# A change to a kernel

A Trainium2 kernel in raw Bass for eight cores. Each change is traced through the code before it is run; then its result is given, and at the end why.

## The inputs

From the reference program:

~~~python
kernel_name = 'mk_sandwich_d1_jaxref_1024_bdba94'
def setup_inputs(seed: int = 0):
    np.random.seed(seed)
    _w = jnp.asarray
    def _L0_attn_setup():
        import jax, jax.numpy as jnp
        import numpy as np
        B, S, H = (8, 2048, 1024)
        key = jax.random.key(seed)
        k1, k2, k3 = jax.random.split(key, 3)
        x = jax.random.normal(k1, (B, S, H), dtype=jnp.float32)
        W_qkv = jax.random.normal(k2, (3 * H, H), dtype=jnp.float32) / np.sqrt(H)
        W_out = jax.random.normal(k3, (H, H), dtype=jnp.float32) / np.sqrt(H)
        return {'x': x, 'W_qkv': W_qkv, 'W_out': W_out}
    _L0_attn_in = _L0_attn_setup()
    def _L0_ffn_setup():
        import jax, jax.numpy as jnp
        import numpy as np
        NUM_EXPERTS = 8
        TOP_K = 2
        key = jax.random.key(seed)
        ks = jax.random.split(key, 4)
        B, S, H, F = (4, 4096, 1024, 4096)
        x = jax.random.normal(ks[0], (B, S, H), dtype=jnp.float32)
        router_w = jax.random.normal(ks[1], (H, NUM_EXPERTS), dtype=jnp.float32) * 0.02
        w1 = jax.random.normal(ks[2], (H, F), dtype=jnp.float32) * 0.02
        b1 = jnp.zeros((F,), dtype=jnp.float32)
        w2 = jax.random.normal(ks[3], (F, H), dtype=jnp.float32) * 0.02
        b2 = jnp.zeros((H,), dtype=jnp.float32)
        return {'x': x, 'router_w': router_w, 'w1': w1, 'b1': b1, 'w2': w2, 'b2': b2}
    _L0_ffn_in = _L0_ffn_setup()
    _d = {
        "L0_attn_x": _L0_attn_in["x"],
        "L0_attn_W_qkv": _L0_attn_in["W_qkv"],
        "L0_attn_W_out": _L0_attn_in["W_out"],
        "L0_ffn_router_w": _L0_ffn_in["router_w"],
        "L0_ffn_w1": _L0_ffn_in["w1"],
        "L0_ffn_b1": _L0_ffn_in["b1"],
        "L0_ffn_w2": _L0_ffn_in["w2"],
        "L0_ffn_b2": _L0_ffn_in["b2"],
    }
    _x0 = _d["L0_attn_x"]
    _d["L0_attn_x"] = jax.random.normal(jax.random.fold_in(jax.random.key(seed), 1), (4, 4096, 1024), dtype=_x0.dtype)
    del _x0
    return _d
~~~

## The kernel

This version passes the check below.

~~~python
import numpy as np
import ml_dtypes
import concourse.bass as bass
import concourse.mybir as mybir
from concourse.bass_utils import run_bass_kernel_spmd
F32 = mybir.dt.float32
BF16 = mybir.dt.bfloat16
AF = mybir.ActivationFunctionType
ALU = mybir.AluOpType
AX = mybir.AxisListType.X
H = 1024
HC = 8
TQ = 2048
NQT = 16
NQG = 4
TKV = 4096
NKT = 32
FF = 4096
NFC = 32
NTP = 16
ENGINES = ("sync", "gpsimd", "vector", "scalar", "tensor")
SEM_OF = {"vector": "vS", "scalar": "sS", "tensor": "tS", "gpsimd": "gS"}
RING = {"sync": ("ySy", 16), "gpsimd": ("yGp", 24)}
SEM_NAMES = (["vS", "sS", "tS", "gS"]
             + [f"ySy{i}" for i in range(16)]
             + [f"yGp{i}" for i in range(24)])
class Queues:
    def __init__(self):
        self.items = {e: [] for e in ENGINES}
        self.count = {n: 0 for n in SEM_NAMES}
        self.issued = {"sync": 0, "gpsimd": 0}
    def put(self, eng, fn, after=(), sig=True):
        name = SEM_OF[eng] if sig else None
        if sig:
            self.count[name] += 1
        self.items[eng].append((tuple(t for t in after if t), fn, name, 1))
        return (name, self.count[name]) if sig else None
    def dma(self, eng, fn, after=()):
        base, size = RING[eng]
        k = self.issued[eng]
        self.issued[eng] += 1
        name = f"{base}{k % size}"
        turn = [(name, self.count[name])] if self.count[name] else []
        self.count[name] += 16
        self.items[eng].append((tuple(t for t in after if t) + tuple(turn),
                                fn, name, 16))
        return (name, self.count[name])
    def now(self, eng):
        n = SEM_OF[eng]
        return (n, self.count[n]) if self.count[n] else None
    def emit(self, block, sems):
        for eng in ENGINES:
            def body(e, items=self.items[eng]):
                seen = {}
                for after, fn, name, inc in items:
                    for s, v in after:
                        if v > seen.get(s, 0):
                            e.wait_ge(sems[s], v)
                            seen[s] = v
                    ins = fn(e)
                    if name is not None:
                        ins.then_inc(sems[name], inc)
            getattr(block, eng)(body)
def build_program():
    nc = bass.Bass("TRN2", target_bir_lowering=False)
    def dram(name, shape, dt, kind="ExternalInput"):
        return nc.dram_tensor(name, shape, dt, kind=kind).ap()
    xo = dram("xo", [TQ, H], F32)
    xr = dram("xr", [TQ, H], F32)
    wq = dram("wq", [H, H], F32)
    wk = dram("wk", [H, H], F32)
    wv = dram("wv", [H, H], F32)
    wo = dram("wo", [H, H], F32)
    w1 = dram("w1", [H, FF], F32)
    w2 = dram("w2", [FF, H], F32)
    b1r = dram("b1r", [128, 32], F32)
    b2t = dram("b2t", [128, H], F32)
    rwr = dram("rwr", [128, 64], F32)
    idb = dram("idb", [128, 128], BF16)
    y = dram("y", [TQ, H], F32, "ExternalOutput")
    qs = dram("qs", [NQT, 128, H], BF16, "Internal")
    x2s = dram("x2s", [NQT, 128, H], F32, "Internal")
    xns = dram("xns", [TQ, H], BF16, "Internal")
    Q = Queues()
    V = lambda fn, after=(), sig=True: Q.put("vector", fn, after, sig)
    A = lambda fn, after=(), sig=True: Q.put("scalar", fn, after, sig)
    G = lambda fn, after=(), sig=True: Q.put("gpsimd", fn, after, sig)
    DS = lambda o, i, after=(): Q.dma(
        "sync", lambda e, o=o, i=i: e.dma_start(o, i), after)
    DG = lambda o, i, after=(): Q.dma(
        "gpsimd", lambda e, o=o, i=i: e.dma_start(o, i), after)
    DT = lambda o, i, after=(): Q.dma(
        "sync", lambda e, o=o, i=i: e.dma_start_transpose(o, i), after)
    def MM(o, l, m, first, last, after=(), sig=False):
        return Q.put("tensor", lambda e, o=o, l=l, m=m, f=first, s=last:
                     e.matmul(o, l, m, start=f, stop=s), after, sig)
    def TP(o, i, after=(), sig=False):
        return Q.put("tensor", lambda e, o=o, i=i:
                     e.transpose(o, i, ident[:, :]), after, sig)
    KB = 1024
    arena = nc.alloc_sbuf_tensor("arena", [128, 212800], mybir.dt.uint8)
    base = nc.sbuf_base - 212800
    def at(name, cols, dt, off):
        return nc.alloc_sbuf_tensor_at(name, [128, cols], dt,
                                       offset=base + off)
    R1, R2 = 0, 64 * KB
    T1, T2, AM, BM = 128 * KB, 144 * KB, 160 * KB, 176 * KB
    ST, QT, SM = 192 * KB, 200 * KB, 204 * KB
    xnT = at("xnT", HC * TKV, BF16, R1)
    w1b = at("w1b", HC * FF, BF16, R1)
    xn = at("xn", NKT * H, BF16, R2)
    w2b = at("w2b", NFC * H, BF16, R2)
    wqb = at("wqb", HC * H, BF16, T1)
    wkb = at("wkb", HC * H, BF16, T2)
    wvb = at("wvb", HC * H, BF16, T1)
    wob = at("wob", HC * H, BF16, T2)
    am = at("am", HC * H, BF16, AM)
    bm = at("bm", HC * H, BF16, AM)
    qst = [at(f"qst{n}", 4 * H, BF16, o)
           for n, o in enumerate((ST, BM, BM + 8 * KB))]
    pb = [at(f"pb{p}", TKV, BF16, T1 + p * 8 * KB) for p in range(2)]
    pT = [at(f"pT{p}", NKT * 128, BF16, T2 + p * 8 * KB) for p in range(2)]
    xf = [at(f"xf{p}", H, F32, BM + p * 4 * KB) for p in range(3)]
    xnb = [at(f"xnb{p}", H, BF16, BM + 12 * KB + p * 2 * KB) for p in range(2)]
    ub = [at(f"ub{p}", H, BF16, ST + p * 2 * KB) for p in range(2)]
    uT = [at(f"uT{p}", H, BF16, ST + 4 * KB + p * 2 * KB) for p in range(2)]
    qt = [at(f"qt{p}", H, BF16, QT + p * 2 * KB) for p in range(2)]
    x2T = [at(f"x2T{p}", HC * 512, BF16, T1 + p * 8 * KB) for p in range(2)]
    h1 = [at("h1a", 16 * 512, BF16, T2), at("h1b", 16 * 512, BF16, AM)]
    x2r = [at(f"x2r{p}", H, F32, BM + p * 4 * KB) for p in range(2)]
    yt = [at(f"yt{p}", H, F32, BM + 8 * KB + p * 4 * KB) for p in range(2)]
    b2b = at("b2b", H, F32, ST)
    small = [SM]
    def sm(name, cols, dt=F32):
        t = at(name, cols, dt, small[0])
        small[0] += (cols * (4 if dt is F32 else 2) + 31) // 32 * 32
        assert small[0] <= 212800
        return t
    ident = sm("ident", 128, BF16)
    eps = sm("eps", 1)
    mhalf = sm("mhalf", 1)
    b1f = sm("b1f", 32)
    rwb = sm("rwb", 64, BF16)
    st = sm("st", 4 * 12)
    mva = sm("mva", 2 * NKT)
    rsa = sm("rsa", NKT)
    nma = sm("nma", NKT)
    nmx = sm("nmx", 8)
    lsm = sm("lsm", 8)
    esm = sm("esm", 8)
    cfs = sm("cfs", 8)
    lws = sm("lws", 8)
    nmi = sm("nmi", 2)
    lsu = sm("lsu", 2)
    lin = sm("lin", 2)
    st1 = sm("st1", 2 * 12)
    st2 = sm("st2", 2 * 12)
    mv1 = sm("mv1", 2 * 2)
    mv2 = sm("mv2", 2 * 2)
    rs1 = sm("rs1", 2)
    rs2 = sm("rs2", 2)
    nm1 = sm("nm1", 2)
    nm2 = sm("nm2", 2)
    rl = sm("rl", 32)
    rmx = sm("rmx", 4)
    rex = sm("rex", 32)
    rsu = sm("rsu", 4)
    rt8 = sm("rt8", 32)
    rw4 = sm("rw4", 8)
    sc = sm("sc", 2 * 4)
    s2 = sm("s2", 2 * 4)
    ve = sm("ve", 2)
    sr = sm("sr", 2)
    pAll = nc.alloc_psum_tensor("pAll", [128, 4096], F32)
    bank = [pAll[:, b * 512:(b + 1) * 512] for b in range(8)]
    pair = [pAll[:, b * 1024:(b + 1) * 1024] for b in range(4)]
    tbank = [pAll[:, b * 512:(b + 1) * 512].bitcast(BF16) for b in range(8)]
    t_eps = V(lambda e: e.memset(eps[:, :], 1e-5))
    t_mh = V(lambda e: e.memset(mhalf[:, :], -0.5))
    t_tab = A(lambda e: e.activation(rex[:, 0:1], eps[:, 0:1], AF.Ln),
              [t_eps])
    t_q, t_k, t_x = [], [[], []], []
    def fetch_x(t, after=()):
        src = xo if t < NQT else xr
        row = (t % NQT) * 128
        t_x.append(DG(xn[:, t * H:(t + 1) * H], src[row:row + 128, :], after))
    t_id = DS(ident[:, :], idb[:, :])
    t_b1 = DS(b1f[:, :], b1r[:, :])
    def fetch_k(c, half):
        row = slice(c * 128, (c + 1) * 128)
        k = slice(half * 512, (half + 1) * 512)
        t_k[half].append(DG(wkb[:, c * H + half * 512:c * H + half * 512 + 512],
                            wk[row, k]))
    for c in range(HC):
        t_q.append(DG(wqb[:, c * H:(c + 1) * H],
                      wq[c * 128:(c + 1) * 128, :]))
        fetch_k(c, c // 4)
        if c == 3:
            for n in range(4):
                fetch_k(n, 1)
    for c in range(4, HC):
        if c == 7:
            fetch_x(1)
        fetch_k(c, 0)
        if c == 4:
            fetch_x(0)
    for t in range(2, NQT):
        fetch_x(t)
    t_xT = [None] * NKT
    def keys(t):
        return xnT[:, t * H:(t + 1) * H].rearrange("p (c k) -> p c k", c=HC)
    def keys4(t, c, n=4):
        return xnT[:, t * H:(t + n) * H].rearrange(
            "p (t c k) -> p c t k", t=n, c=HC)[:, c]
    t_ln = [None] * NKT
    t_rs = {}
    units = [[t] for t in range(12)] + [[t, t + 1] for t in range(12, NKT, 2)]
    def columns(u, buf):
        t = units[u]
        return buf[:, t[0]:t[-1] + 1]
    def moments(u):
        t = units[u]
        return mva[:, 2 * t[0]:2 * t[-1] + 2].rearrange("p (t k) -> p t k",
                                                        k=2)
    def stats_x(u):
        agg = []
        for t in units[u]:
            s = (t % 4) * 12
            xt = xn[:, t * H:(t + 1) * H]
            a = V(lambda e, s=s, xt=xt: e.bn_stats(st[:, s:s + 6],
                                                   xt[:, 0:512]), [t_x[t]])
            b = V(lambda e, s=s, xt=xt: e.bn_stats(st[:, s + 6:s + 12],
                                                   xt[:, 512:1024]))
            agg.append(V(lambda e, s=s, t=t: e.bn_aggr(
                mva[:, 2 * t:2 * t + 2], st[:, s:s + 12]), [a, b]))
        mv, r = moments(u), columns(u, rsa)
        a = A(lambda e: e.activation(r, mv[:, :, 1], AF.Ln, bias=eps[:, 0:1]),
              agg + [t_eps])
        t_rs[u] = A(lambda e: e.activation(r, r, AF.Exp, scale=-0.5), [a])
    def apply_x(u):
        mv, r, m = moments(u), columns(u, rsa), columns(u, nma)
        a = V(lambda e: e.scalar_tensor_tensor(m, mv[:, :, 0], -1.0, r,
                                               ALU.mult, ALU.mult), [t_rs[u]])
        for t in units[u]:
            xt = xn[:, t * H:(t + 1) * H]
            t_ln[t] = V(lambda e, xt=xt, t=t: e.tensor_scalar(
                xt, xt, rsa[:, t:t + 1], nma[:, t:t + 1], ALU.mult, ALU.add),
                [a])
            if t >= NTP:
                t_xT[t] = DT(keys(t), xt, [t_ln[t]])
    units_done = [0]
    applied = [0]
    def norm_apply():
        if applied[0] < units_done[0]:
            apply_x(applied[0])
            applied[0] += 1
    def norm_next():
        u = units_done[0]
        stats_x(u)
        if applied[0] < u:
            norm_apply()
        units_done[0] += 1
    free = {}
    def transpose_x(t):
        b = 6 + t % 2
        for j in range(HC):
            tok = TP(tbank[b][:, j * 128:(j + 1) * 128],
                     xn[:, t * H + j * 128:t * H + (j + 1) * 128],
                     [t_ln[t], t_id, free[b]] if j == 0 else (), j == HC - 1)
        dst = keys(t)
        src = tbank[b].rearrange("p (c t) -> p c t", c=HC)
        t_xT[t] = free[b] = A(lambda e: e.copy(dst, src), [tok])
    t_am = [[None] * HC, [None] * HC]
    part = [at(f"part{i}", 512, F32, R2 + 32 * KB + i * 2 * KB)
            for i in range(HC)]
    rest = [at(f"rest{i}", 512, F32, R2 + 48 * KB + i * 2 * KB)
            for i in range(4)]
    t_part = [None] * HC
    def am_step(i, half, c, b, first, last, aft):
        return MM(bank[b], wqb[:, c * H + i * 128:c * H + (i + 1) * 128],
                  wkb[:, c * H + half * 512:c * H + (half + 1) * 512],
                  first, last, aft, last)
    def scaled(eng, o, b, tok):
        if eng == "act":
            return A(lambda e: e.mul(o, bank[b], 0.03125), [tok])
        return V(lambda e: e.tensor_scalar(o, bank[b], 0.03125, None,
                                           ALU.mult), [tok])
    def am_cols(i, half):
        return am[:, i * H + half * 512:i * H + (half + 1) * 512]
    for c in range(4):
        for i in range(HC):
            tok = am_step(i, 0, c, i, c == 0, c == 3,
                          [t_q[c], t_k[0][c]] if i == 0 else ())
            if c == 3:
                t_part[i] = free[i] = scaled("dve" if i % 2 else "act",
                                             part[i][:, :], i, tok)
    for rows in (range(4), range(4, HC)):
        for c in range(4):
            for i in rows:
                aft = [t_k[1][c]] if i == 0 else []
                if c == 0:
                    aft.append(free[i])
                am_step(i, 1, c, i, c == 0, False, aft)
    for c in range(4, HC):
        for i in range(HC):
            tok = am_step(i, 1, c, i, False, c == HC - 1,
                          [t_q[c], t_k[1][c]] if i == 0 else ())
            if c == HC - 1:
                t_am[1][i] = free[i] = scaled("dve" if i % 2 else "act",
                                              am_cols(i, 1), i, tok)
    norm_next()
    last_bank = (0, 1, 2, 3, 4, 5, 7, 6)
    t_last = [None] * HC
    def last_step(i, c):
        aft = [t_k[0][c]] if i == 0 else []
        if c == 4:
            aft.append(free[last_bank[i]])
        t_last[i] = am_step(i, 0, c, last_bank[i], c == 4, c == HC - 1, aft)
    def last_out(i):
        b, o, p = last_bank[i], am_cols(i, 0), part[i][:, :]
        if i % 2 == 0:
            t_am[0][i] = free[b] = V(lambda e: e.scalar_tensor_tensor(
                o, bank[b], 0.03125, p, ALU.mult, ALU.add),
                [t_last[i], t_part[i]])
        else:
            r = rest[i // 2][:, :]
            free[b] = scaled("act", r, b, t_last[i])
            t_am[0][i] = G(lambda e: e.tensor_tensor(o, r, p, ALU.add),
                           [free[b], t_part[i]])
    for c in range(4, 7):
        for i in range(7):
            last_step(i, c)
    norm_apply()
    transpose_x(0)
    norm_next()
    for i in range(7):
        last_step(i, 7)
        if i == 0:
            last_out(0)
            norm_apply()
    for c in range(4, HC):
        last_step(7, c)
    t_amm = t_last[7]
    for i in (1, 6, 3, 2, 5, 4, 7):
        last_out(i)
    t_v, t_o = [], []
    for c in range(0, HC, 2):
        t_v.append(DG(
            wvb[:, c * H:(c + 2) * H].rearrange("p (c o) -> p c o", c=2),
            wv[c * 128:(c + 2) * 128, :].rearrange("(c p) o -> p c o", p=128),
            [t_amm]))
        t_o.append(DG(
            wob[:, c * H:(c + 2) * H].rearrange("p (c o) -> p c o", c=2),
            wo[c * 128:(c + 2) * 128, :].rearrange("(c p) o -> p c o", p=128),
            [t_amm]))
    for t in range(NQT, NKT):
        fetch_x(t, t_am[0] if t == NQT else ())
    t_rw = DG(rwb[:, :], rwr[:, :])
    t_qt, t_s = {}, {}
    def load_q(i):
        t_qt[i] = DS(qt[i % 2][:, :], qs[i],
                     [t_qs[i], t_s.get((i - 2, 3))])
    t_qs = [None] * NQT
    rot = [0]
    def next_free():
        b = rot[0] % 6
        rot[0] += 1
        return b
    def q_part(g, j, b, t0, n):
        for i in range(HC):
            aft = []
            if i == 0:
                aft = t_xT[4 * g + t0:4 * g + t0 + n]
                if t0 == 0:
                    aft.append(free[b])
            if g == 0 and t0 == 0 and j % 4 == 0:
                aft.append(t_am[j // 4][i])
            tok = MM(bank[b][:, t0 * 128:(t0 + n) * 128],
                     am[:, i * H + j * 128:i * H + (j + 1) * 128],
                     keys4(4 * g + t0, i, n),
                     i == 0, i == HC - 1, aft, i == HC - 1)
        return tok
    def q_out(g, j, b, tok, toks):
        o = qst[g % 3][:, :].rearrange("p (k j t) -> p k j t", k=4,
                                       j=HC)[:, :, j]
        s = bank[b].rearrange("p (k t) -> p k t", k=4)
        war = t_qs[4 * (g - 3)] if g >= 3 else None
        free[b] = A(lambda e: e.copy(o, s), [tok, war])
        toks.append(free[b])
    t_qo = []
    def store_q(g):
        d = DS(qs[4 * g:4 * g + 4].rearrange("k p f -> p k f"),
               qst[g % 3][:, :].rearrange("p (k f) -> p k f", k=4), t_qo[g])
        for k in range(4):
            t_qs[4 * g + k] = d
    t_bm = []
    def form_b(n):
        hc, half = n // 2, n % 2
        b = next_free()
        for c in range(HC):
            aft = [free[b]] if c == 0 else []
            if n == 0:
                aft += [t_v[c // 2], t_o[c // 2]]
            tok = MM(bank[b], wvb[:, c * H + hc * 128:c * H + (hc + 1) * 128],
                     wob[:, c * H + half * 512:c * H + (half + 1) * 512],
                     c == 0, c == HC - 1, aft, c == HC - 1)
        o = bm[:, hc * H + half * 512:hc * H + (half + 1) * 512]
        free[b] = A(lambda e: e.copy(o, bank[b]), [tok])
        t_bm.append(free[b])
    norm_at = {1: (0, 2, 5, 7), 3: (6,)}
    for g in range(NQG):
        toks = []
        if g == 0:
            first = [(4, 0), (5, 1), (6, 3), (7, 2), (0, 4), (1, 5)]
            for j, b in first[:2]:
                q_part(0, j, b, 0, 1)
            transpose_x(1)
            for j, b in first[2:4]:
                q_part(0, j, b, 0, 1)
            norm_next()
            norm_next()
            norm_apply()
            for j, b in first[:4]:
                q_part(0, j, b, 1, 1)
            q_part(0, 0, 4, 0, 2)
            transpose_x(2)
            q_part(0, 1, 5, 0, 2)
            transpose_x(3)
            norm_next()
            for j, b in first:
                q_part(0, j, b, 2, 1)
            norm_next()
            done = []
            for n, (j, b) in enumerate(first):
                done.append((j, b, q_part(0, j, b, 3, 1)))
                if n == 1:
                    q_out(0, *done[0], toks)
                    q_out(0, *done[1], toks)
                    norm_next()
                    transpose_x(4)
            norm_next()
            transpose_x(5)
            for d in done[2:4]:
                q_out(0, *d, toks)
            done.append((2, 0, q_part(0, 2, 0, 0, 4)))
            transpose_x(6)
            norm_next()
            q_part(0, 3, 1, 0, 2)
            transpose_x(7)
            done.append((3, 1, q_part(0, 3, 1, 2, 2)))
            for d in done[4:]:
                q_out(0, *d, toks)
            norm_next()
            rot[0] = 2
        if g == 2:
            norm_apply()
        for j in range(HC if g else 0):
            if j in norm_at.get(g, ()):
                norm_next()
            b = next_free()
            q_out(g, j, b, q_part(g, j, b, 0, 4), toks)
            if g < 3 and j in (0, 2, 4, 6):
                transpose_x(4 * (g + 1) + j // 2)
        t_qo.append(toks)
        if g == 0:
            store_q(0)
        if g == 1:
            load_q(0)
            load_q(1)
    rot[0] = 2
    for n in range(16):
        if n in (1, 3, 6, 8, 11, 13, 15):
            norm_next()
        form_b(n)
    norm_apply()
    t_bmm = Q.now("tensor")
    for g in (3, 1, 2):
        store_q(g)
    t_xf = {}
    t_exp, t_cf, t_resc, t_pT = {}, {}, {}, {}
    t_rows = []
    t_ctx, t_ub, t_uT, t_out = {}, {}, {}, {}
    t_x2, t_x2s, t_xnb, t_xns = {}, {}, {}, {}
    t_rstd = {}
    pair_free = {p: [free[2 * p], free[2 * p + 1]] for p in range(4)}
    out_free = []
    def load_x(i):
        t_xf[i] = DG(xf[i % 3][:, :], xo[i * 128:(i + 1) * 128, :],
                     [t_x2s.get(i - 3), t_xnb.get(i - 3), t_qs[4], t_qs[8]])
    def scores(i, c, pr=None):
        p = i % 2
        wide = i == NQT - 1 and c == 2
        if pr is None:
            pr = 3 if wide else c % 2
        aft = [t_qt[i]] + (out_free if wide else pair_free[pr])
        if i == 0:
            aft = aft + t_xT[8 * c:8 * c + 8]
        for j in range(HC):
            for hf in range(2):
                k = c * 1024 + hf * 512
                tok = MM(bank[2 * pr + hf], qt[p][:, j * 128:(j + 1) * 128],
                         keys4(k // 128, j),
                         j == 0, j == HC - 1,
                         aft if j == 0 and hf == 0 else (),
                         j == HC - 1 and hf == 1)
        t_s[(i, c)] = tok
        n = nmx[:, p * 4 + c:p * 4 + c + 1]
        mx = V(lambda e: e.tensor_reduce(n, pair[pr], AX, ALU.max,
                                         negate=True),
               [tok, t_cf.get(i - 2)])
        o = pb[p][:, c * 1024:(c + 1) * 1024]
        l = lsm[:, p * 4 + c:p * 4 + c + 1]
        t_exp[(i, c)] = A(
            lambda e: e.activation(o, pair[pr], AF.Exp, bias=n, accum_out=l),
            [mx, t_bmm, t_cf.get(i - 2), t_pT.get(i - 2)])
        pair_free[pr] = [t_exp[(i, c)]]
        if wide:
            out_free[:] = [t_exp[(i, c)]]
    def softmax_tail(i):
        p = i % 2
        sl = slice(p * 4, p * 4 + 4)
        nm_, l_, e_, c_, w_ = (x[:, sl] for x in (nmx, lsm, esm, cfs, lws))
        mi, su, li = (x[:, p:p + 1] for x in (nmi, lsu, lin))
        a = V(lambda e: e.tensor_reduce(mi, nm_, AX, ALU.min),
              [t_exp[(i, 3)]])
        a = A(lambda e: e.activation(e_, nm_, AF.Exp, bias=mi, scale=-1.0),
              [a])
        a = V(lambda e: e.tensor_tensor(w_, e_, l_, ALU.mult), [a])
        a = V(lambda e: e.reduce_sum(su, w_, axis=AX), [a])
        a = V(lambda e: e.reciprocal(li, su), [a])
        t_cf[i] = V(lambda e: e.tensor_scalar(c_, e_, li, None, ALU.mult),
                    [a])
    def rescale(i):
        p = i % 2
        t_resc[i] = []
        for c in range(4):
            o = pb[p][:, c * 1024:(c + 1) * 1024]
            t_resc[i].append(V(lambda e, o=o, c=c: e.tensor_scalar(
                o, o, cfs[:, p * 4 + c:p * 4 + c + 1], None, ALU.mult),
                [t_cf[i]]))
    def transpose_p(i):
        p = i % 2
        t_pT[i] = DT(pT[p][:, :].rearrange("p (b q) -> p b q", q=128),
                     pb[p][:, :], t_resc[i] + [t_ctx.get(i - 2), t_bmm])
    def context(i):
        p = i % 2
        for kb in range(NKT):
            for hf in range(2):
                aft = []
                if hf == 0 and kb == 0:
                    aft = [t_pT[i], t_ub.get(i - 1)]
                    if i == 0:
                        aft += pair_free[2]
                tok = MM(bank[4 + hf], pT[p][:, kb * 128:(kb + 1) * 128],
                         xn[:, kb * H + hf * 512:kb * H + (hf + 1) * 512],
                         kb == 0, kb == NKT - 1, aft,
                         hf == 1 and (kb == NKT - 1 or
                                      i == NQT - 1 and kb % 4 == 3))
                if i == NQT - 1 and hf == 1 and kb % 4 == 3:
                    t_rows.append(tok)
        t_ctx[i] = tok
    def copy_u(i):
        o = ub[i % 2][:, :]
        t_ub[i] = A(lambda e: e.copy(o, pair[2]),
                    [t_ctx[i], t_uT.get(i - 2), t_qs[NQT - 1]])
    def transpose_u(i):
        p = i % 2
        t_uT[i] = DT(uT[p][:, :].rearrange("p (b q) -> p b q", q=128),
                     ub[p][:, :], [t_ub[i], t_out.get(i - 2)])
    def out_proj(i):
        p = i % 2
        for j in range(HC):
            for hf in range(2):
                aft = []
                if j == 0 and hf == 0:
                    aft = [t_uT[i]] + out_free
                    if i == 0:
                        aft += t_bm
                tok = MM(bank[6 + hf], uT[p][:, j * 128:(j + 1) * 128],
                         bm[:, j * H + hf * 512:j * H + (hf + 1) * 512],
                         j == 0, j == HC - 1, aft, j == HC - 1 and hf == 1)
        t_out[i] = tok
    def rstd_gp(i, mv, r, after):
        p = i % 2
        a = V(lambda e: e.tensor_scalar(ve[:, p:p + 1],
                                        mv[:, 2 * p + 1:2 * p + 2], 1e-5,
                                        None, ALU.add), after)
        return G(lambda e: e.tensor_tensor(r, ve[:, p:p + 1], mhalf[:, :],
                                           ALU.pow), [a, t_mh])
    def norm_small(i, src, stt, mv, rs, nm, after):
        p = i % 2
        s = p * 12
        a = V(lambda e: e.bn_stats(stt[:, s:s + 6], src[:, 0:512]), after)
        b = V(lambda e: e.bn_stats(stt[:, s + 6:s + 12], src[:, 512:1024]))
        a = V(lambda e: e.bn_aggr(mv[:, 2 * p:2 * p + 2], stt[:, s:s + 12]),
              [a, b])
        r = rs[:, p:p + 1]
        if i >= NQT - 3:
            a = rstd_gp(i, mv, r, [a])
        else:
            a = A(lambda e: e.activation(r, mv[:, 2 * p + 1:2 * p + 2], AF.Ln,
                                         bias=eps[:, 0:1]), [a])
            a = A(lambda e: e.activation(r, r, AF.Exp, scale=-0.5), [a])
        return V(lambda e: e.scalar_tensor_tensor(
            nm[:, p:p + 1], mv[:, 2 * p:2 * p + 1], -1.0, r,
            ALU.mult, ALU.mult), [a])
    def finish_a(i):
        p = i % 2
        x = xf[i % 3][:, :]
        a = norm_small(i, pair[3], st1, mv1, rs1, nm1, [t_out[i]])
        if i >= NQT - 3:
            a = V(lambda e: e.tensor_scalar(x, x, nm1[:, p:p + 1], None,
                                            ALU.add), [a, t_xf[i]])
        else:
            a = A(lambda e: e.activation(x, x, AF.Identity,
                                         bias=nm1[:, p:p + 1]),
                  [a, t_xf[i]])
        t_x2[i] = V(lambda e: e.scalar_tensor_tensor(
            x, pair[3], rs1[:, p:p + 1], x, ALU.mult, ALU.add), [a])
        out_free[:] = [t_x2[i]]
        t_x2s[i] = DG(x2s[i], x, [t_x2[i]])
    def finish_b(i):
        p = i % 2
        x = xf[i % 3][:, :]
        o = xnb[p][:, :]
        a = norm_small(i, x, st2, mv2, rs2, nm2, [t_x2[i]])
        if i >= NQT - 3:
            t_xnb[i] = V(lambda e: e.tensor_scalar(
                o, x, rs2[:, p:p + 1], nm2[:, p:p + 1], ALU.mult, ALU.add),
                [a, t_xns.get(i - 2)])
        else:
            t_xnb[i] = A(lambda e: e.activation(
                o, x, AF.Identity, bias=nm2[:, p:p + 1],
                scale=rs2[:, p:p + 1]), [a, t_xns.get(i - 2)])
        t_xns[i] = DG(xns[i * 128:(i + 1) * 128, :], o, [t_xnb[i]])
    t_x2T, t_w1, t_w2, t_f1 = {}, [], [], {}
    def load_x2T(g):
        war = [t_pT[NQT - 2 + g]] + t_w2[5:6] if g < 2 else [t_f1[(g - 2, NFC - 1)]]
        t_x2T[g] = DT(x2T[g % 2][:, :].rearrange("p (c t) -> p c t", t=512),
                      xns[g * 512:(g + 1) * 512, :],
                      [t_xns[4 * g + k] for k in range(4)] + war)
    def load_w1(n, after):
        t_w1.append(DG(
            w1b[:, n * 4096:(n + 1) * 4096].rearrange(
                "p (c f) -> p c f", c=HC),
            w1[:, n * 512:(n + 1) * 512].rearrange("(c p) f -> p c f", p=128),
            [t_s[(NQT - 1, n // 2)], after]))
    def load_w2():
        for n in range(8):
            t_w2.append(DG(
                w2b[:, n * 4 * H:(n + 1) * 4 * H].rearrange(
                    "p (c o) -> p c o", c=4),
                w2[n * 512:(n + 1) * 512, :].rearrange("(c p) o -> p c o",
                                                       p=128),
                [t_rows[n]]))
    load_x(0)
    load_x(1)
    scores(0, 0, 0)
    scores(0, 1, 1)
    scores(0, 2, 3)
    scores(1, 0, 2)
    scores(0, 3, 0)
    load_q(2)
    load_x(2)
    softmax_tail(0)
    rescale(0)
    transpose_p(0)
    scores(1, 1, 1)
    scores(1, 2, 3)
    scores(1, 3, 2)
    out_free[:] = pair_free[3]
    softmax_tail(1)
    rescale(1)
    scores(2, 0)
    scores(2, 1)
    context(0)
    transpose_p(1)
    for i in range(1, NQT - 3):
        copy_u(i - 1)
        transpose_u(i - 1)
        if i > 1:
            scores(i + 1, 0)
            scores(i + 1, 1)
        scores(i + 1, 2)
        if i == 1:
            scores(i + 1, 3)
        out_proj(i - 1)
        finish_a(i - 1)
        if i > 1:
            scores(i + 1, 3)
        load_q(i + 2)
        finish_b(i - 1)
        load_x(i + 2)
        softmax_tail(i + 1)
        rescale(i + 1)
        context(i)
        transpose_p(i + 1)
    t_h1, t_f2, t_y, t_ys, t_x2r, t_s2 = ({} for _ in range(6))
    f_free = {}
    o_free = {}
    t_b2 = None
    slot = [0]
    def next_bank():
        b = slot[0] % 4
        slot[0] += 1
        return b
    def ffn1(g, fc):
        b = next_bank()
        aft = [f_free[b], t_w1[fc // 4], t_x2T[g]]
        for j in range(HC):
            f = fc // 4 * 4096 + j * 512 + fc % 4 * 128
            tok = MM(bank[b], w1b[:, f:f + 128],
                     x2T[g % 2][:, j * 512:(j + 1) * 512],
                     j == 0, j == HC - 1, aft if j == 0 else (), j == HC - 1)
        t_f1[(g, fc)] = tok
        return lambda: gelu(g, fc, b, tok)
    def gelu(g, fc, b, tok):
        o = h1[fc // 16][:, (fc % 16) * 512:(fc % 16 + 1) * 512]
        war = []
        if g == 0:
            war = [t_ctx[NQT - 2] if fc < 8 else t_ctx[NQT - 1]
                   if fc < 16 else t_out[NQT - 1]]
        f_free[b] = t_h1[(g, fc)] = A(
            lambda e: e.activation(o, bank[b], AF.Gelu_apprx_tanh,
                                   bias=b1f[:, fc:fc + 1]),
            [tok, t_b1] + war)
    def router(g):
        q = g % 2
        b = next_bank()
        for k in range(4):
            for j in range(HC):
                tok = MM(bank[b][:, k * 8:(k + 1) * 8],
                         x2T[q][:, j * 512 + k * 128:j * 512 + (k + 1) * 128],
                         rwb[:, j * 8:(j + 1) * 8], j == 0, j == HC - 1,
                         [f_free[b], t_rw] if k == 0 and j == 0 else (),
                         k == 3 and j == HC - 1)
        v4 = lambda x: x.rearrange("p (t k) -> p t k", k=8)
        wide = lambda x: x.unsqueeze(2).to_broadcast([128, 4, 8])
        lg, ex = v4(rl[:, :]), v4(rex[:, :])
        a = V(lambda e: e.tensor_reduce(rmx[:, :], v4(bank[b][:, 0:32]), AX,
                                        ALU.max), [tok, t_s2.get(g - 1)])
        a = V(lambda e: e.tensor_tensor(lg, v4(bank[b][:, 0:32]),
                                        wide(rmx[:, :]), ALU.subtract), [a])
        f_free[b] = a
        a = A(lambda e: e.activation(rex[:, :], rl[:, :], AF.Exp),
              [a, t_tab])
        a = V(lambda e: e.tensor_reduce(rsu[:, :], ex, AX, ALU.add), [a])
        a = V(lambda e: e.reciprocal(rsu[:, :], rsu[:, :]), [a])
        a = V(lambda e: e.tensor_tensor(lg, ex, wide(rsu[:, :]), ALU.mult),
              [a])
        tops = []
        for k in range(4):
            tops.append(V(lambda e, k=k: e.max(rt8[:, k * 8:(k + 1) * 8],
                                               rl[:, k * 8:(k + 1) * 8]), [a]))
        t8 = v4(rt8[:, :])
        a = V(lambda e: e.tensor_tensor(rsu[:, :], t8[:, :, 0], t8[:, :, 1],
                                        ALU.add), tops)
        a = V(lambda e: e.reciprocal(rsu[:, :], rsu[:, :]), [a])
        a0 = V(lambda e: e.tensor_tensor(rw4[:, 0:4], t8[:, :, 0], rsu[:, :],
                                         ALU.mult), [a])
        a1 = V(lambda e: e.tensor_tensor(rw4[:, 4:8], t8[:, :, 1], rsu[:, :],
                                         ALU.mult), [a])
        s = sc[:, q * 4:(q + 1) * 4]
        z = s2[:, q * 4:(q + 1) * 4]
        a = V(lambda e: e.tensor_tensor(s, rw4[:, 0:4], rw4[:, 4:8], ALU.add),
              [a0, a1])
        t_s2[g] = V(lambda e: e.tensor_tensor(z, s, s, ALU.mult), [a])
    def ffn2_part(g, k, pr, fc, hf):
        aft = [t_h1[(g, fc)]]
        if g == 0:
            aft.append(t_w2[fc // 4])
        if fc == 0:
            aft.append(o_free.get(pr))
            if pr < 2:
                aft += [f_free[2 * pr], f_free[2 * pr + 1]]
        l = h1[fc // 16][:, (fc % 16) * 512 + k * 128:
                         (fc % 16) * 512 + (k + 1) * 128]
        return MM(bank[2 * pr + hf], l,
                  w2b[:, fc * H + hf * 512:fc * H + (hf + 1) * 512],
                  fc == 0, fc == NFC - 1, aft, fc == NFC - 1)
    def ffn2(g, ks, fcs=range(NFC)):
        for fc in fcs:
            for k in ks:
                pr = pair_of(g, k)
                for hf in range(2):
                    t_f2[(4 * g + k, hf)] = ffn2_part(g, k, pr, fc, hf)
    def pair_of(g, k):
        return k if g == 0 else 2 + k % 2
    def ffn2_last(cuts, banks):
        pieces = []
        for c0, c1, b in zip(cuts[:-1], cuts[1:], banks):
            o = bank[b][:, 0:c1 - c0]
            for fc in range(NFC):
                f = (fc % 16) * 512 + 384
                tok = MM(o, h1[fc // 16][:, f:f + 128],
                         w2b[:, fc * H + c0:fc * H + c1],
                         fc == 0, fc == NFC - 1,
                         [t_h1[(3, fc)], o_free[b // 2]], fc == NFC - 1)
            pieces.append((slice(c0, c1), o, tok))
        return pieces
    def load_x2r(t):
        war = [t_y.get(t - 2)]
        if t < 2:
            war += [t_x2s[13 + x] for x in range(3)] + [t_xnb[15]]
        t_x2r[t] = DG(x2r[t % 2][:, :], x2s[t], war + [t_x2s[t]])
    def finish_y(g, k, pr, pieces=None):
        t = 4 * g + k
        p = t % 2
        x, o = x2r[p], yt[p]
        sd, s, w = st1, p * 12, 512
        if pieces:
            sd, s, w = st, 0, 256
        parts = pieces or [(slice(0, 1024), pair[pr], t_f2[(t, 1)])]
        war = [t_x2s[15], t_xns[15], t_xns[14]] if t < 2 else t_ys[t - 2]
        st_done = []
        for c, acc, done in parts:
            a = V(lambda e, c=c, acc=acc: e.tensor_tensor(
                o[:, c], acc, b2b[:, c], ALU.add), [done, t_b2] + war)
            for h in range(c.start // w, c.stop // w):
                st_done.append(V(lambda e, h=h: e.bn_stats(
                    sd[:, s + 6 * h:s + 6 * h + 6],
                    o[:, h * w:(h + 1) * w]), [a]))
        o_free[pr] = a
        if pr < 2:
            f_free[2 * pr] = f_free[2 * pr + 1] = a
        a = V(lambda e: e.bn_aggr(mv1[:, 2 * p:2 * p + 2],
                                  sd[:, s:s + 6 * H // w]), st_done)
        a0 = a
        mean, var = mv1[:, 2 * p:2 * p + 1], mv1[:, 2 * p + 1:2 * p + 2]
        q = (g % 2) * 4 + k
        v_, r_, n_ = (x_[:, p:p + 1] for x_ in (ve, sr, nm1))
        a = V(lambda e: e.tensor_scalar(v_, var, s2[:, q:q + 1], 1e-5,
                                        ALU.mult, ALU.add), [a, t_s2[g]])
        a = G(lambda e: e.tensor_tensor(rs1[:, p:p + 1], v_, mhalf[:, :],
                                        ALU.pow), [a, t_mh])
        centred = []
        if pieces:
            centred = [V(lambda e, c=c: e.tensor_scalar(
                o[:, c], o[:, c], mean, None, ALU.subtract), [a0])
                for c in (slice(0, 512), slice(512, 1024))]
        a = V(lambda e: e.tensor_scalar(r_, rs1[:, p:p + 1], sc[:, q:q + 1],
                                        None, ALU.mult), [a])
        if not centred:
            t_n = V(lambda e: e.scalar_tensor_tensor(
                n_, mean, -1.0, r_, ALU.mult, ALU.mult), [a])
            a = A(lambda e: e.activation(x[:, :], x[:, :], AF.Identity,
                                         bias=n_), [t_n, t_x2r[t]])
        t_ys[t] = []
        for c, acc, done in parts:
            t_y[t] = V(lambda e, c=c: e.scalar_tensor_tensor(
                o[:, c], o[:, c], r_, x[:, c], ALU.mult, ALU.add),
                [a, t_x2r[t]] + centred)
            t_ys[t].append(DS(y[t * 128:(t + 1) * 128, c], o[:, c],
                              [t_y[t]]))
    e = NQT - 1
    copy_u(e - 3)
    transpose_u(e - 3)
    load_q(e)
    for c in range(4):
        scores(e - 1, c)
    softmax_tail(e - 1)
    rescale(e - 1)
    transpose_p(e - 1)
    load_x2T(0)
    for c in range(4):
        scores(e, c)
    f_free = {b: t_exp[(e, 3)] for b in range(4)}
    softmax_tail(e)
    rescale(e)
    context(e - 2)
    copy_u(e - 2)
    transpose_u(e - 2)
    transpose_p(e)
    for n in range(2):
        load_w1(n, t_pT[e - 1])
    out_proj(e - 3)
    finish_a(e - 3)
    finish_b(e - 3)
    for n in range(2, 8):
        load_w1(n, t_pT[e])
    context(e - 1)
    copy_u(e - 1)
    transpose_u(e - 1)
    out_proj(e - 2)
    finish_a(e - 2)
    finish_b(e - 2)
    load_x(e)
    for fc in range(6):
        ffn1(0, fc)()
    context(NQT - 1)
    load_w2()
    copy_u(NQT - 1)
    transpose_u(NQT - 1)
    out_proj(NQT - 2)
    finish_a(NQT - 2)
    finish_b(NQT - 2)
    for fc in range(6, 16):
        ffn1(0, fc)()
    held = [ffn1(0, fc) for fc in (16, 17, 18)]
    out_proj(NQT - 1)
    for h in held:
        h()
    finish_a(NQT - 1)
    finish_b(NQT - 1)
    t_b2 = DS(b2b[:, :], b2t[:, :], [t_out[NQT - 1], t_uT[NQT - 1]])
    o_free = {2: t_ub[NQT - 1], 3: t_x2[NQT - 1]}
    for g in range(4):
        if g + 1 < 4:
            load_x2T(g + 1)
        when = 29 if g == 0 else 22
        for fc in range(19 if g == 0 else 0, when):
            ffn1(g, fc)()
            if g == 1 and fc in (3, 7):
                finish_y(0, 2 + fc // 4, 2 + fc // 4)
        router(g)
        for fc in range(when, NFC):
            ffn1(g, fc)()
        load_x2r(4 * g)
        load_x2r(4 * g + 1)
        if g == 0:
            ffn2(0, (2, 3, 0, 1), range(24))
            for k in range(4):
                ffn2(0, (k,), range(24, NFC))
            for k in range(2):
                finish_y(0, k, k)
                load_x2r(k + 2)
            continue
        for k in range(4):
            pr = pair_of(g, k)
            if g == 3 and k == 3:
                finish_y(g, k, pr, ffn2_last((0, 512, 768, 1024), (6, 7, 4)))
            else:
                ffn2(g, (k,))
                finish_y(g, k, pr)
            if k < 2:
                load_x2r(4 * g + k + 2)
    ends = [(n, v) for n, v in Q.count.items() if n[0] == "y" and v]
    Q.put("sync", lambda e: e.nop(), ends, sig=False)
    sems = {n: nc.alloc_semaphore(n) for n in SEM_NAMES}
    with nc.Block("init") as b0:
        for n, eng in enumerate(ENGINES):
            def clear(e, own=SEM_NAMES[n::len(ENGINES)]):
                for s in own:
                    e.sem_clear(sems[s])
            getattr(b0, eng)(clear)
    with nc.Block() as block:
        Q.emit(block, sems)
    return nc
def _prep_inputs(L0_attn_x, L0_attn_W_qkv, L0_attn_W_out, L0_ffn_router_w,
                 L0_ffn_w1, L0_ffn_b1, L0_ffn_w2, L0_ffn_b2):
    f32 = np.float32
    x = np.ascontiguousarray(np.asarray(L0_attn_x, dtype=f32))
    Wqkv = np.asarray(L0_attn_W_qkv, dtype=f32)
    Wout = np.asarray(L0_attn_W_out, dtype=f32)
    rw = np.asarray(L0_ffn_router_w, dtype=f32)
    w1 = np.ascontiguousarray(np.asarray(L0_ffn_w1, dtype=f32))
    w2 = np.ascontiguousarray(np.asarray(L0_ffn_w2, dtype=f32))
    b1 = np.asarray(L0_ffn_b1, dtype=f32)
    b2 = np.asarray(L0_ffn_b2, dtype=f32)
    wq_ = np.ascontiguousarray(Wqkv[0::3, :])
    wk_ = np.ascontiguousarray(Wqkv[1::3, :])
    wv_ = np.ascontiguousarray(Wqkv[2::3, :])
    wo_ = np.ascontiguousarray(Wout.T)
    b1r = np.ascontiguousarray(b1.reshape(32, 128).T)
    b2t = np.ascontiguousarray(np.broadcast_to(b2, (128, H)))
    rwr = np.ascontiguousarray(rw.reshape(8, 128, 8).transpose(1, 0, 2)
                               .reshape(128, 64))
    idb = np.eye(128, dtype=ml_dtypes.bfloat16)
    shared = dict(wq=wq_, wk=wk_, wv=wv_, wo=wo_, w1=w1, w2=w2,
                  b1r=b1r, b2t=b2t, rwr=rwr, idb=idb)
    in_maps = []
    for c in range(8):
        b, h = c // 2, c % 2
        m = dict(shared)
        m["xo"] = np.ascontiguousarray(x[b, h * TQ:(h + 1) * TQ, :])
        m["xr"] = np.ascontiguousarray(x[b, (1 - h) * TQ:(2 - h) * TQ, :])
        in_maps.append(m)
    return in_maps
def kernel(L0_attn_x, L0_attn_W_qkv, L0_attn_W_out, L0_ffn_router_w,
           L0_ffn_w1, L0_ffn_b1, L0_ffn_w2, L0_ffn_b2):
    in_maps = _prep_inputs(L0_attn_x, L0_attn_W_qkv, L0_attn_W_out,
                           L0_ffn_router_w, L0_ffn_w1, L0_ffn_b1,
                           L0_ffn_w2, L0_ffn_b2)
    nc = build_program()
    res = run_bass_kernel_spmd(nc, in_maps, core_ids=list(range(8)))
    out = np.empty((4, 4096, 1024), dtype=np.float32)
    for c in range(8):
        b, h = c // 2, c % 2
        out[b, h * TQ:(h + 1) * TQ, :] = res.results[c]["y"]
    return out
~~~

## The check

Each version is built for the chip and then run in the instruction-level simulator with its race detector on. The run must end, and the outputs must be finite and agree with the reference within bounds. A version can fail by a data race, a semaphore race, a deadlock, NaN or inf, wrong values, a read of memory that it has not written, or a refusal by the build. The simulator fills memory that was never written with NaN and refuses most reads of bytes that still belong to an earlier tile.

## Change 1, to the kernel above

~~~diff
--- before.py
+++ after.py
@@ -171,6 +171,7 @@
     s2 = sm("s2", 2 * 4)
     ve = sm("ve", 2)
     sr = sm("sr", 2)
+    lnw = sm("lnw", 1)
     pAll = nc.alloc_psum_tensor("pAll", [128, 4096], F32)
     bank = [pAll[:, b * 512:(b + 1) * 512] for b in range(8)]
     pair = [pAll[:, b * 1024:(b + 1) * 1024] for b in range(4)]
@@ -261,20 +262,30 @@
             norm_apply()
         units_done[0] += 1
     free = {}
-    def transpose_x(t):
+    t_half = {}
+    def transpose_x(t, halves=False):
         b = 6 + t % 2
+        toks = []
         for j in range(HC):
             tok = TP(tbank[b][:, j * 128:(j + 1) * 128],
                      xn[:, t * H + j * 128:t * H + (j + 1) * 128],
-                     [t_ln[t], t_id, free[b]] if j == 0 else (), j == HC - 1)
+                     [t_ln[t], t_id, free[b]] if j == 0 else (),
+                     j == HC - 1 or halves and j == 3)
+            toks.append(tok)
         dst = keys(t)
         src = tbank[b].rearrange("p (c t) -> p c t", c=HC)
-        t_xT[t] = free[b] = A(lambda e: e.copy(dst, src), [tok])
+        if halves:
+            t_half[t] = A(lambda e: e.copy(dst[:, 0:4], src[:, 0:4]),
+                          [toks[3]])
+            t_xT[t] = free[b] = A(lambda e: e.copy(dst[:, 4:8], src[:, 4:8]),
+                                  [tok])
+        else:
+            t_xT[t] = free[b] = A(lambda e: e.copy(dst, src), [tok])
     t_am = [[None] * HC, [None] * HC]
     part = [at(f"part{i}", 512, F32, R2 + 32 * KB + i * 2 * KB)
             for i in range(HC)]
     rest = [at(f"rest{i}", 512, F32, R2 + 48 * KB + i * 2 * KB)
-            for i in range(4)]
+            for i in range(5)]
     t_part = [None] * HC
     def am_step(i, half, c, b, first, last, aft):
         return MM(bank[b], wqb[:, c * H + i * 128:c * H + (i + 1) * 128],
@@ -318,12 +329,12 @@
         t_last[i] = am_step(i, 0, c, last_bank[i], c == 4, c == HC - 1, aft)
     def last_out(i):
         b, o, p = last_bank[i], am_cols(i, 0), part[i][:, :]
-        if i % 2 == 0:
+        if i in (0, 2, 6):
             t_am[0][i] = free[b] = V(lambda e: e.scalar_tensor_tensor(
                 o, bank[b], 0.03125, p, ALU.mult, ALU.add),
                 [t_last[i], t_part[i]])
         else:
-            r = rest[i // 2][:, :]
+            r = rest[i // 2 if i % 2 else 4][:, :]
             free[b] = scaled("act", r, b, t_last[i])
             t_am[0][i] = G(lambda e: e.tensor_tensor(o, r, p, ALU.add),
                            [free[b], t_part[i]])
@@ -369,10 +380,13 @@
     def q_part(g, j, b, t0, n):
         for i in range(HC):
             aft = []
+            rows = range(4 * g + t0, 4 * g + t0 + n)
             if i == 0:
-                aft = t_xT[4 * g + t0:4 * g + t0 + n]
+                aft = [t_half.get(t, t_xT[t]) for t in rows]
                 if t0 == 0:
                     aft.append(free[b])
+            elif i == 4:
+                aft = [t_xT[t] for t in rows if t in t_half]
             if g == 0 and t0 == 0 and j % 4 == 0:
                 aft.append(t_am[j // 4][i])
             tok = MM(bank[b][:, t0 * 128:(t0 + n) * 128],
@@ -414,7 +428,7 @@
             first = [(4, 0), (5, 1), (6, 3), (7, 2), (0, 4), (1, 5)]
             for j, b in first[:2]:
                 q_part(0, j, b, 0, 1)
-            transpose_x(1)
+            transpose_x(1, True)
             for j, b in first[2:4]:
                 q_part(0, j, b, 0, 1)
             norm_next()
@@ -446,7 +460,7 @@
             transpose_x(6)
             norm_next()
             q_part(0, 3, 1, 0, 2)
-            transpose_x(7)
+            transpose_x(7, True)
             done.append((3, 1, q_part(0, 3, 1, 2, 2)))
             for d in done[4:]:
                 q_out(0, *d, toks)
@@ -786,16 +800,22 @@
                     t_f2[(4 * g + k, hf)] = ffn2_part(g, k, pr, fc, hf)
     def pair_of(g, k):
         return k if g == 0 else 2 + k % 2
+    t_bias = {}
+    def put_bias(cuts, banks, n):
+        c0, c1, b = cuts[n], cuts[n + 1], banks[n]
+        t_bias[n] = V(lambda e: e.tensor_copy(bank[b][:, 0:c1 - c0],
+                                              b2b[:, c0:c1]),
+                      [t_b2, o_free[b // 2]])
     def ffn2_last(cuts, banks):
         pieces = []
-        for c0, c1, b in zip(cuts[:-1], cuts[1:], banks):
+        for n, (c0, c1, b) in enumerate(zip(cuts[:-1], cuts[1:], banks)):
             o = bank[b][:, 0:c1 - c0]
             for fc in range(NFC):
                 f = (fc % 16) * 512 + 384
                 tok = MM(o, h1[fc // 16][:, f:f + 128],
                          w2b[:, fc * H + c0:fc * H + c1],
-                         fc == 0, fc == NFC - 1,
-                         [t_h1[(3, fc)], o_free[b // 2]], fc == NFC - 1)
+                         False, fc == NFC - 1,
+                         [t_h1[(3, fc)], t_bias[n]], fc == NFC - 1)
             pieces.append((slice(c0, c1), o, tok))
         return pieces
     def load_x2r(t):
@@ -814,12 +834,16 @@
         war = [t_x2s[15], t_xns[15], t_xns[14]] if t < 2 else t_ys[t - 2]
         st_done = []
         for c, acc, done in parts:
-            a = V(lambda e, c=c, acc=acc: e.tensor_tensor(
-                o[:, c], acc, b2b[:, c], ALU.add), [done, t_b2] + war)
-            for h in range(c.start // w, c.stop // w):
-                st_done.append(V(lambda e, h=h: e.bn_stats(
-                    sd[:, s + 6 * h:s + 6 * h + 6],
-                    o[:, h * w:(h + 1) * w]), [a]))
+            if pieces:
+                src, a = acc, done
+            else:
+                src = o[:, c]
+                a = V(lambda e, src=src, acc=acc, c=c: e.tensor_tensor(
+                    src, acc, b2b[:, c], ALU.add), [done, t_b2] + war)
+            for h in range(0, c.stop - c.start, w):
+                n = s + 6 * ((c.start + h) // w)
+                st_done.append(V(lambda e, n=n, h=h, src=src: e.bn_stats(
+                    sd[:, n:n + 6], src[:, h:h + w]), [a]))
         o_free[pr] = a
         if pr < 2:
             f_free[2 * pr] = f_free[2 * pr + 1] = a
@@ -829,17 +853,24 @@
         mean, var = mv1[:, 2 * p:2 * p + 1], mv1[:, 2 * p + 1:2 * p + 2]
         q = (g % 2) * 4 + k
         v_, r_, n_ = (x_[:, p:p + 1] for x_ in (ve, sr, nm1))
-        a = V(lambda e: e.tensor_scalar(v_, var, s2[:, q:q + 1], 1e-5,
-                                        ALU.mult, ALU.add), [a, t_s2[g]])
-        a = G(lambda e: e.tensor_tensor(rs1[:, p:p + 1], v_, mhalf[:, :],
-                                        ALU.pow), [a, t_mh])
         centred = []
         if pieces:
-            centred = [V(lambda e, c=c: e.tensor_scalar(
-                o[:, c], o[:, c], mean, None, ALU.subtract), [a0])
-                for c in (slice(0, 512), slice(512, 1024))]
-        a = V(lambda e: e.tensor_scalar(r_, rs1[:, p:p + 1], sc[:, q:q + 1],
-                                        None, ALU.mult), [a])
+            a = A(lambda e: e.activation(v_, var, AF.Ln, bias=eps[:, 0:1],
+                                         scale=s2[:, q:q + 1]),
+                  [a, t_s2[g], t_lnw])
+            a = A(lambda e: e.activation(r_, v_, AF.Exp, scale=-0.5,
+                                         bias=lnw[:, 0:1]), [a])
+            centred = [V(lambda e, c=c, acc=acc: e.tensor_scalar(
+                o[:, c], acc, mean, None, ALU.subtract), [a0] + war)
+                for c, acc, _ in parts]
+        else:
+            a = V(lambda e: e.tensor_scalar(v_, var, s2[:, q:q + 1], 1e-5,
+                                            ALU.mult, ALU.add), [a, t_s2[g]])
+            a = G(lambda e: e.tensor_tensor(rs1[:, p:p + 1], v_, mhalf[:, :],
+                                            ALU.pow), [a, t_mh])
+            a = V(lambda e: e.tensor_scalar(r_, rs1[:, p:p + 1],
+                                            sc[:, q:q + 1], None, ALU.mult),
+                  [a])
         if not centred:
             t_n = V(lambda e: e.scalar_tensor_tensor(
                 n_, mean, -1.0, r_, ALU.mult, ALU.mult), [a])
@@ -917,6 +948,11 @@
             ffn1(g, fc)()
         load_x2r(4 * g)
         load_x2r(4 * g + 1)
+        if g == 3:
+            t_lnw = A(lambda e: e.activation(lnw[:, 0:1], s2[:, 7:8], AF.Ln),
+                      [t_s2[3]])
+            t_lnw = V(lambda e: e.tensor_scalar(lnw[:, 0:1], lnw[:, 0:1], 0.5,
+                                                None, ALU.mult), [t_lnw])
         if g == 0:
             ffn2(0, (2, 3, 0, 1), range(24))
             for k in range(4):
@@ -927,11 +963,15 @@
             continue
         for k in range(4):
             pr = pair_of(g, k)
+            cuts, banks = (0, 512, 768, 1024), (6, 7, 4)
             if g == 3 and k == 3:
-                finish_y(g, k, pr, ffn2_last((0, 512, 768, 1024), (6, 7, 4)))
+                finish_y(g, k, pr, ffn2_last(cuts, banks))
             else:
                 ffn2(g, (k,))
                 finish_y(g, k, pr)
+            if g == 3 and k in (1, 2):
+                for n in ((0, 1), (2,))[k - 1]:
+                    put_bias(cuts, banks, n)
             if k < 2:
                 load_x2r(4 * g + k + 2)
     ends = [(n, v) for n, v in Q.count.items() if n[0] == "y" and v]
~~~

### Trace

1. The diff, hunk by hunk.
- `lnw`: a new one-column fp32 tile in the `sm` area.
- `transpose_x(t, halves)`: an extra tS signal at `j == 3`. The ScalarE copy out of `tbank[b]` splits into chunks 0:4 (after `toks[3]`) and 4:8 (after `tok`). New `t_half`.
- `rest`: five tiles instead of four.
- `last_out`: i = 4 moves from VectorE to ScalarE plus GpSimd, through `rest[4]`.
- `q_part`: at i == 0 it waits on `t_half` where present, at i == 4 on `t_xT`.
- `transpose_x(1, True)` and `transpose_x(7, True)`: bank 7 both times.
- `put_bias`: VectorE copies `b2b` into banks 6, 7, 4. `ffn2_last` runs every matmul with `start=False`.
- `finish_y`, pieces path: `bn_stats` and the centring read PSUM directly. `r_` comes from ScalarE Ln and Exp.
- Main loop: `t_lnw` at g == 3, and `put_bias` calls after k = 1 and k = 2.

2. Space. `lnw` adds 32 bytes under a limit of 212800, so the sum is made in bytes. SM = 204 × 1024 = 208896, which leaves 3904.
- ident 256, eps 32, mhalf 32, b1f 128, rwb 128, st 192: 768.
- mva 256, rsa 128, nma 128: 1280.
- Eight tiles nmx to lin at 32: 1536.
- st1, st2 at 96: 1728.
- mv1 to nm2, six at 32: 1920.
- rl 128, rmx 32, rex 128, rsu 32, rt8 128, rw4 32: 2400.
- sc, s2, ve, sr: 2528. lnw: 2560.

The assert holds with 1344 bytes spare.

3. `rest[4]` lies at R2 + 48 KB + 8 KB, that is R2 + 56 to 58 KB. `xn` tiles are 2 KB each, so it aliases tile 28. Does the load of tile 28 overwrite it early? `fetch_x(t, t_am[0] if t == NQT else ())` makes the GpSimd queue wait at tile 16 on all of `t_am[0]`, which now holds the gS token of the add for i = 4. Tile 28's DMA is issued behind that wait. The add waits on `free[b]` and `t_part[4]`, so it reads written bytes. Indices for i = 1, 3, 5, 7, 4 give rest 0, 1, 2, 3, 4, all distinct. `free[4]` is the ScalarE read of `last_bank[4] = 4`, and `q_part(0, 0, 4, 0, 2)` waits on it. This hunk is closed by the wait on `t_am[0]`.

4. `transpose_x(1, True)` by hand. b = 6 + 1 % 2 = 7. `tbank[7]` is `pAll[:, 3584:4096]` seen as bf16: 1024 elements, 2048 bytes per partition, exactly one bank. Transpose j writes bytes 256j to 256j + 255 on all 128 partitions.
- j = 0 waits on `t_ln[1]`, `t_id`, `free[7]`.
- j = 1, 2: no wait, no signal.
- j = 3: signals tS = n.
- j = 4, 5, 6: `after` is `()`, no wait.
- j = 7: signals tS = n + 1.

On ScalarE, `e.copy(dst[:, 0:4], src[:, 0:4])` waits only on `[toks[3]]`, tS ≥ n, and reads bytes 0 to 1023 of bank 7.

5. Is that read ordered against the transposes j = 4 to 7, which write bytes 1024 to 2047 of the same bank? The copy does not wait for n + 1. The transposes wait on no sS value, since only j == 0 carries waits. Could an earlier ScalarE wait already cover n + 1? The ScalarE items ahead of the copy are `last_out` evacuations and norm activations. Their tS tokens (`t_last[...]`) were all issued before this transpose, so they are below n. Nothing orders the pair. The Trainium skill, page "PSUM — Partial Sum Buffer", states that a TensorE write and a ScalarE read on one bank and quadrant at once raise `PSUM_COLLISION` even on disjoint columns, and that PSUM is to be guarded by bank and quadrant, not by address. Both accesses cover all four quadrants of bank 7. The earlier form, one copy after `tok`, had the whole bank quiet. The missing order holds on every schedule, and overlapping the two is the purpose of the split. This is a PSUM bank conflict.

6. `transpose_x(7, True)`: 6 + 7 % 2 = 7, the same code, the same unordered pair a little later in group 0.

7. `q_part` waits. For tile 1, `q_part(0, 4, 0, 1, 1)` waits on `t_half[1]` at i = 0 and reads chunks 0 to 3, then waits on `t_xT[1]` at i = 4 for chunks 4 to 7. `q_part(0, 3, 1, 2, 2)` has rows 2 and 3, not in `t_half`. Tile 7 is first read in g = 1, rows 4 to 7, with both waits. The next transpose into bank 7 waits on `free[7]`, the second copy, and sS counts the first copy below it. The SBUF side is ordered.

8. `put_bias` and the written-bits. At g = 3, `pair_of` gives pairs 2, 3, 2 for k = 0, 1, 2. After k = 1, banks 6 (512 columns) and 7 (256 columns) are seeded after `o_free[3]`, the add of tile 13, which waited on `t_f2[(13, 1)]`. After k = 2, bank 4 is seeded after `o_free[2]` of tile 14. The same skill page states that VectorE writes leave the bits alone and that a matmul without the first flag adds where the bit is set. The last first-flag matmul on each bank was `fc == 0` of `ffn2_part`, which wrote all 512 columns on 128 partitions and set them all. By the written bits alone, the seed is therefore added to. The writes are fp32, legal for VectorE, and each piece waits on `t_bias[n]`. With `b2` zero in these inputs, the seed is zero either way.

9. Pieces path of `finish_y(3, 3)`. n = (c.start + h) // 256 × 6 gives 0, 6, 12, 18, matching `bn_aggr` over 24 columns. Each `bn_stats` reads bank 6, 7 or 4 after its own `done`. The centring waits on `a0` and `war = t_ys[13]`, which frees `yt[1]`. Each instruction has one PSUM input.

10. The arithmetic. q = 1 × 4 + 3 = 7, so `s2[:, 7:8]` is right. `lnw` = 0.5 ln(s²) = ln s, with s near 1. `r_` = exp(−0.5 ln(var·s² + eps) + ln s) = s / sqrt(var·s² + eps), the old value. `t_lnw` is bound before k = 3 and is waited on ahead of Ln. The ScalarE write to `ve[:, 1]` follows tile 13's GpSimd read through the VectorE chain `r_`, `bn_aggr`. The write to `sr[:, 1]` follows tile 13's last VectorE reader through the same `bn_aggr` token. These close.

11. Weighing. Space, `rest[4]`, the `q_part` waits and the new scale all close on printed lines. This fault stands: the half copy from bank 7 is unordered with transposes 4 to 7 into bank 7, first at tile 1 near the start of the kernel, again at tile 7. A detector that went by bytes alone would see disjoint ranges and let it pass, which is the remaining chance of a pass. The check counts a bank conflict as a race, so the forecast is a data race at `transpose_x(1, True)`.

Verdict before the run: it fails with a data race (chance of passing: 10 in 100).

### Result

The version failed with a data race.

~~~text
PsumBankConflict: PSUM bank conflict (core 0): Activation READ(pAll) and the earlier PE WRITE(pAll) both use PSUM bank 7, partitions 0-31, and nothing orders them: the earlier instruction is PE instruction #160 and engine Activation is only synchronized with PE instructions through #156.
Prior Instruction I-3571 :  PE Matmult out=[dt.bfloat16@pAll_set+8064:[[8192, 128], [1, 128]]] in=[dt.bfloat16@ident_80_set:[[128, 128], [1, 128]], dt.bfloat16@xn_45_set+1920:[[32768, 128], [1, 128]]] start_tensor_calc=True stop_tensor_calc=True is_transpose=True tile_size=(128, 128) tile_position=(0, 0)  update:S[tS]++1
Current Instruction I-2433 : ACT TensorCopy out=[dt.bfloat16@xnT_43_set+1024:[[32768, 128], [1, 512]]] in=[dt.bfloat16@pAll_set+7168:[[8192, 128], [1, 512]]]  update:S[sS]++1
~~~

## Why change 1 failed

Another version passed the same check. Against the failing version (the hunks that bear on the fault; 4 others are left out):

~~~diff
--- before.py
+++ after.py
@@ -265,18 +265,16 @@
     t_half = {}
     def transpose_x(t, halves=False):
         b = 6 + t % 2
-        toks = []
         for j in range(HC):
             tok = TP(tbank[b][:, j * 128:(j + 1) * 128],
                      xn[:, t * H + j * 128:t * H + (j + 1) * 128],
                      [t_ln[t], t_id, free[b]] if j == 0 else (),
-                     j == HC - 1 or halves and j == 3)
-            toks.append(tok)
+                     j == HC - 1)
         dst = keys(t)
         src = tbank[b].rearrange("p (c t) -> p c t", c=HC)
         if halves:
             t_half[t] = A(lambda e: e.copy(dst[:, 0:4], src[:, 0:4]),
-                          [toks[3]])
+                          [tok])
             t_xT[t] = free[b] = A(lambda e: e.copy(dst[:, 4:8], src[:, 4:8]),
                                   [tok])
         else:
~~~

The deciding rule comes from the Trainium skill, page "PSUM — Partial Sum Buffer": a TensorE write and a ScalarE read on one bank × quadrant collide even on disjoint columns. The message enforces the same rule.

`transpose_x(1, True)` uses bank 6 + 1 % 2 = 7, which starts at bf16 element 7168. I-2433 reads 512 elements from 7168 into `xnT` at 1024, so it is `e.copy(dst[:, 0:4], src[:, 0:4])` for tile 1. It waits on `[toks[3]]` only. I-3571 writes at 8064 = 7168 + 7 × 128 from `xn` at 1920 = 1024 + 7 × 128, so it is transpose j = 7. The gap from #156 to #160 matches j = 3 to j = 7. Transposes 4 to 7 carry no wait, so nothing orders them with the copy.

In the original kernel the single copy waited on `[tok]`, the signal of j = 7. Hunk 1 restores that: `t_half[t]` waits on `[tok]` and the signal at `j == 3` goes. This cures the fault, since both copies start after the last write to the bank. It also cures the same pair at `transpose_x(7, True)`, which was not run in the failing version.

A chip would be harmed: by that page, overlapping accesses raise `PSUM_COLLISION` and colliding reads mostly return wrong data.

The trace in hindsight. Step 5 decided it, on the right cause: bank 7, tile 1, the half copy waiting on `toks[3]` only. One statement there is incomplete: "The ScalarE items ahead of the copy are `last_out` evacuations and norm activations" omits the copy of `transpose_x(0)` and the `t_part` and `t_am[1]` evacuations. Their tS tokens are also below n, so the finding holds. The sums of step 2 (2560 used, 1344 spare) and the indices of steps 3, 7, 8, 9 and 10 recount correctly. The message settles the doubt of step 11: the detector goes by bank and quadrant, not by bytes. The tile 7 pair of step 6 and the bias seed and PSUM reads of steps 8 and 9 are not run.

To carry over. When a PSUM evacuation is split so that part of it starts on an earlier TensorE signal, work out the bank and quadrants of the early read and of the TensorE writes still to come. If they share a bank × quadrant, disjoint columns do not help, and the two must be ordered, as here by making the read wait for the last write.
